# A change to a kernel

A Trainium2 kernel in raw Bass. Each change is traced through the code before it is run; then its result is given, and at the end why.

## The inputs

The reference program's inputs, by name, type and shape:

~~~text
L0_attn_x: float32 [1, 2048, 128]
L0_attn_Wq: float32 [128, 128]
L0_attn_Wk: float32 [128, 128]
L0_attn_Wv: float32 [128, 128]
L0_attn_Wo: float32 [128, 128]
L0_attn_Wf1: float32 [128, 8]
L0_attn_Wf2: float32 [8, 128]
L0_attn_Wg1: float32 [128, 8]
L0_attn_Wg2: float32 [8, 128]
L0_attn_norm_weight: float32 [128]
L0_ffn_gate_w: float32 [8, 128]
L0_ffn_we_gate: float32 [8, 128, 344]
L0_ffn_we_up: float32 [8, 128, 344]
L0_ffn_we_down: float32 [8, 344, 128]
L0_ffn_sw_gate: float32 [128, 344]
L0_ffn_sw_up: float32 [128, 344]
L0_ffn_sw_down: float32 [344, 128]
~~~

## The kernel

This version passes the check below. Parts that the changes do not touch are left out, as marked.

~~~python
from contextlib import ExitStack
import concourse.bass as bass
from concourse import mybir
P = 128
F32 = mybir.dt.float32
F32R = mybir.dt.float32r
I32 = mybir.dt.int32
ALU = mybir.AluOpType
ACT = mybir.ActivationFunctionType
AX_X = mybir.AxisListType.X
CHUNK = 512
TILES = CHUNK // P
EPS = 1e-5
RSQRT_MAGIC = 0x5F3759DF
NEWTON_STEPS = 3
def build(nc, x, Wq, Wk, Wv, Wo, Wf1, Wf2, Wg1, Wg2, norm_weight, gate_w,
          we_gate, we_up, we_down, sw_gate, sw_up, sw_down, out):
    _, TOKENS, E = x.shape
    D = Wf1.shape[1]
    HEADS = E // D
    NE, _, FD = we_gate.shape
    NX = NE + 1
    CHUNKS = TOKENS // CHUNK
    SCALE = float(D) ** -0.5
    ROWS = [(j, min(P, FD - j)) for j in range(0, FD, P)]
    NJ = len(ROWS)
    STEPS = NX * NJ
    LO = 32
    STAGE = 2
    HEAD = 5
    EARLY_AT = {0: [0, 1], 1: [2], 2: [3], 4: [4], 7: [5], 8: [6], 10: [7], 12: [8], 13: [9], 16: [10],
                18: [11], 19: [12], 20: [13]}
    LATE_AT = {1: [14], 2: [15], 3: [16], 5: [17], 6: [18], 8: [19], 9: [20], 11: [21], 12: [22], 15: [23],
               17: [24], 19: [25]}
    END_AT = {STEPS - HEAD + 1: [0], STEPS - HEAD + 2: [1], STEPS - HEAD + 3: [2], STEPS - HEAD + 4: [3]}
    EARLY, LATE = range(0, 14), range(14, 26)
    LATE_STEP = {stage: slot + HEAD for slot, stages in LATE_AT.items() for stage in stages}
    assert E == P and TOKENS % CHUNK == 0 and STEPS % 3 == 0 and NE % 2 == 0
    with ExitStack() as ctx:
        def sb(name, shape, dt=F32):
            return ctx.enter_context(nc.sbuf_tensor(name, shape, dt))
        def bank(name):
            return ctx.enter_context(nc.psum_tensor(name, [P, CHUNK], F32))
        def sem(name):
            return ctx.enter_context(nc.semaphore(name))
        w_out = sb("w_out", [P, E])
        raw_fg1 = sb("raw_fg1", [P, 2, D])
        raw_fg2 = sb("raw_fg2", [D, 2, E])
        raw_route = sb("raw_route", [NE, E])
        norm_w = sb("norm_w", [P, 1])
        raw_gu = sb("raw_gu", [P, STAGE, 2, FD])
        raw_down = sb("raw_down", [P, STAGE, NJ, E])
        proj_hi = sb("proj_hi", [P, 4, E], F32R)
        proj_lo = sb("proj_lo", [P, 4, E], F32R)
        vrep_hi = sb("vrep_hi", [P, D, E], F32R)
        vrep_lo = sb("vrep_lo", [P, D, E], F32R)
        fg1_t = sb("fg1_t", [D, 2, E])
        route_t = sb("route_t", [P, NE])
# ... lines 59 to 63 left out
        head_of = sb("head_of", [P, HEADS])
        head_rows = sb("head_rows", [HEADS, P])
        pick_v = sb("pick_v", [P, D, E], F32R)
        pick_expert = sb("pick_expert", [LO + NE, NE, P], F32R)
        x_res = sb("x_res", [P, TOKENS // P, E])
        stats = sb("stats", [P, TOKENS // P, 6])
        x_mom = sb("x_mom", [P, TOKENS // P, 2])
        x_rs = sb("x_rs", [P, TOKENS // P])
        moments = sb("moments", [P, TILES, 2])
        var_eps = sb("var_eps", [P, TILES * HEADS])
# ... lines 74 to 78 left out
        xn_hi = sb("xn_hi", [P, CHUNK], F32R)
        xn_lo = sb("xn_lo", [P, CHUNK], F32R)
# ... lines 81 to 89 left out
        og = sb("og", [P, CHUNK])
        rs_rows = sb("rs_rows", [HEADS, CHUNK])
        turns = sb("turns", [P, CHUNK])
# ... lines 93 to 110 left out
        h_hi = sb("h_hi", [P, 3, CHUNK], F32R)
        h_lo = sb("h_lo", [P, 3, CHUNK], F32R)
        y_t = sb("y_t", [P, CHUNK])
        y_stats = sb("y_stats", [P, TILES, 6])
        y_mom = sb("y_mom", [P, TILES, 2])
        raw_qkv = y_t[:, 0:3 * E].rearrange("p (w e) -> p w e", w=3)
        pick_expert_f = xs[0:LO + NE].rearrange("p a b -> p (a b)").rearrange("p (e m) -> p e m", e=NE)
        gate_ps = [bank("gate_ps0"), bank("gate_ps1")]
        up_ps = [bank("up_ps0"), bank("up_ps1")]
        y_ps = bank("y_ps")
        w_ps = bank("w_ps")
        a_ps = bank("a_ps")
        o_ps = bank("o_ps")
        a_tok = a_ps[:].rearrange("p (i e) -> p i e", e=E)
        w_tok = w_ps[:].rearrange("p (i e) -> p i e", e=E)
        x_in_landed = [sem(f"x_in_landed{c}") for c in range(CHUNKS)]
        attn_w_landed = sem("attn_w_landed")
        small_w_landed = sem("small_w_landed")
        expert_landed = [sem(f"expert_landed{e}") for e in range(NX)]
        out_stored = sem("out_stored")
        pool_const = sem("pool_const")
        consts_made = sem("consts_made")
        stage_cleared = sem("stage_cleared")
        cw_cleared = sem("cw_cleared")
        keys_made = sem("keys_made")
        small_turned = sem("small_turned")
        small_copied = sem("small_copied")
        fg_composed = sem("fg_composed")
        attn_w_hi = sem("attn_w_hi")
        attn_w_ready = sem("attn_w_ready")
        pick_copied = sem("pick_copied")
# ... lines 142 to 144 left out
        xn_turned = sem("xn_turned")
        xn_hi_made = sem("xn_hi_made")
        xn_lo_made = sem("xn_lo_made")
        qk_projected = sem("qk_projected")
        qk_made = sem("qk_made")
        fg_projected = sem("fg_projected")
        fg_made = sem("fg_made")
        og_made = sem("og_made")
        sq_made = sem("sq_made")
        sq_summed = sem("sq_summed")
# ... lines 155 to 172 left out
        v_spread = sem("v_spread")
        kv_made = sem("kv_made")
        scanned = sem("scanned")
        carried = sem("carried")
        qs_made = sem("qs_made")
# ... lines 178 to 190 left out
        down_done = sem("down_done")
        y_copied = sem("y_copied")
        y_turned = sem("y_turned")
        y_read = sem("y_read")
        x_out_made = sem("x_out_made")
        x_chain = sem("x_chain")
        late_chain = sem("late_chain")
        y_chain = sem("y_chain")
        def atleast(eng, s, value):
            if not (isinstance(value, int) and value <= 0):
                eng.wait_ge(s, value)
        def cols(c):
            return bass.ds(c * CHUNK, CHUNK)
        def ff_cols(c):
            return bass.ds((c % 2) * CHUNK, CHUNK)
        def tile_of(buf, c, i):
            return buf[:, bass.ds(c * TILES + i, 1), :].squeeze(1)
        def tiles(c):
            return bass.ds(c * TILES, TILES)
        def three(out_ap, w_hi, w_lo, v_hi, v_lo, start=True, stop=True):
            nc.tensor.matmul(out_ap, w_hi, v_hi, start=start, stop=False)
            nc.tensor.matmul(out_ap, w_hi, v_lo, start=False, stop=False)
            return nc.tensor.matmul(out_ap, w_lo, v_hi, start=False, stop=stop)
# ... lines 214 to 226 left out
        def program(eng, feed_forward, late, early, end, expert=None, late_counted=None):
            split = 0
            for stage in EARLY:
                early(stage, 0)
                if expert and stage in (1, 3, 11, 12):
                    expert(split)
                    split += 1
            for stage in EARLY:
                if stage + LATE[0] in LATE:
                    late(stage + LATE[0], 0)
                early(stage, 1)
                if expert and stage % 2 == 1 and split < NX:
                    expert(split)
                    split += 1
            if late_counted:
                late_counted()
            for n in range(HEAD):
                feed_forward(n, 0, False)
            with eng.Fori(0, CHUNKS - 2) as c:
                round_of(c, feed_forward, late, early, end)
            round_of(CHUNKS - 2, feed_forward, late, None, end)
            for n in range(HEAD, STEPS):
                feed_forward(n, CHUNKS - 1, False)
            for n in range(2):
                feed_forward(n, CHUNKS, False)
            for stage in range(4):
                end(stage, CHUNKS - 1)
        def spread_bank(c, v):
            return gate_ps[0] if isinstance(c, int) and c < 2 and v % 2 else a_ps
        block = ctx.enter_context(nc.Block())
        @block.sync
        def _(sp):
            def load_expert(n):
                landed = expert_landed[n]
                gate, up, down = ((sw_gate, sw_up, sw_down) if n == 0
                                  else (we_gate[n - 1], we_up[n - 1], we_down[n - 1]))
                s = n % STAGE
                if n >= STAGE:
                    sp.wait_ge(expert_lo, n - STAGE + 1)
                sp.dma_start(raw_gu[:, s, 0, :], gate).then_inc(landed, 16)
                sp.dma_start(raw_gu[:, s, 1, :], up).then_inc(landed, 16)
                if n == 0:
                    sp.wait_ge(stage_cleared, 1)
                whole = FD // P * P
                sp.dma_start(raw_down[:, s, 0:FD // P, :],
                             down[0:whole, :].rearrange("(j p) e -> p j e", p=P)).then_inc(landed, 16)
                sp.dma_start(raw_down[0:FD - whole, s, FD // P, :], down[whole:FD, :]).then_inc(landed, 16)
            x_tok = x[0].rearrange("(i p) e -> p i e", p=P)
            sp.dma_start(x_res[:, 0:TILES, :], x_tok[:, 0:TILES, :]).then_inc(x_in_landed[0], 16)
            for i, w in enumerate((Wq, Wk, Wv)):
                sp.dma_start(raw_qkv[:, i, :], w).then_inc(attn_w_landed, 16)
            load_expert(0)
            for c in range(1, CHUNKS):
                sp.dma_start(x_res[:, c * TILES:(c + 1) * TILES, :],
                             x_tok[:, c * TILES:(c + 1) * TILES, :]).then_inc(x_in_landed[c], 16)
            for n in range(1, NX):
                load_expert(n)
            out_tok = out[0].rearrange("(i p) e -> p i e", p=P)
            with sp.Fori(0, CHUNKS) as c:
                sp.wait_ge(x_out_made, c + 1)
                sp.dma_start(out_tok[:, tiles(c), :], x_res[:, tiles(c), :]).then_inc(out_stored, 16)
            sp.wait_ge(out_stored, 16 * CHUNKS)
        @block.gpsimd
        def _(pool):
# ... lines 291 to 309 left out
            nc.gpsimd.affine_select(out=pick_expert_f, in_=pick_expert_f, compare_op=ALU.not_equal,
                                    fill=1.0, base=-LO, pattern=[[-1, NE], [0, P]],
                                    channel_multiplier=1).then_inc(consts_made, 1)
            nc.gpsimd.memset(raw_down[:], 0.0).then_inc(stage_cleared, 1)
            nc.gpsimd.memset(cw_rows[:].bitcast(F32), 0.0).then_inc(cw_cleared, 1)
            nc.gpsimd.memset(prob[:, :, NE:2 * NE], -1.0)
            nc.gpsimd.memset(keys[:], -1.0).then_inc(keys_made, 1)
            def early(s, c):
                if 5 <= s < 5 + D:
                    v = s - 5
                    pool.wait_ge(scanned, D * c + v + 1)
                    pool.nop(nofuse=True)
                    nc.gpsimd.tensor_copy(carry[:, v:v + 1], state[:, v % 2, CHUNK - 1:CHUNK]).then_inc(carried, 1)
                    pool.wait_ge(qs_hi_made, D * c + v + 1)
                    nc.gpsimd.tensor_tensor(qs_lo[:, v % 2, :], qs[:, v % 2, :], qs_hi[:, v % 2, :].bitcast(F32),
                                            ALU.subtract).then_inc(qs_lo_made, 1)
            def late(s, c):
                pass
            def end(s, c):
                pass
            def feed_forward(n, c, beside):
                if isinstance(c, int) and c == CHUNKS and n == 1:
                    return
                if n >= 1 or not (isinstance(c, int) and c == 0):
                    before = (n - 1) % STEPS
                    pool.wait_ge(h_hi_made, STEPS * c + n)
                    nc.gpsimd.tensor_tensor(h_lo[:, before % 3, :], h[:, before % 2, :],
                                            h_hi[:, before % 3, :].bitcast(F32),
                                            ALU.subtract).then_inc(h_lo_made, 1)
                e, j = divmod(n, NJ)
                if j == 1 and e < NE and not (isinstance(c, int) and c == CHUNKS):
                    pool.wait_ge(xs_hi_made, NE * c + e + 1)
                    nc.gpsimd.tensor_tensor(xs_lo[:, e % 2, :], xs[:, e % 2, :], xs_hi[:, e % 2, :].bitcast(F32),
                                            ALU.subtract).then_inc(xs_lo_made, 1)
            def expert(n):
                pool.wait_ge(expert_hi, n + 1)
                s = n % STAGE
                nc.gpsimd.tensor_tensor(gu_lo[:, n], raw_gu[:, s], gu_hi[:, n].bitcast(F32), ALU.subtract)
                nc.gpsimd.tensor_tensor(down_lo[:, n], raw_down[:, s], down_hi[:, n].bitcast(F32),
                                        ALU.subtract).then_inc(expert_lo, 1)
            program(pool, feed_forward, late, early, end, expert)
        @block.scalar
        def _(act):
            act.dma_start(raw_fg1[:, 0, :], Wf1).then_inc(small_w_landed, 16)
            act.dma_start(raw_fg1[:, 1, :], Wg1).then_inc(small_w_landed, 16)
            act.dma_start(raw_fg2[:, 0, :], Wf2).then_inc(small_w_landed, 16)
            act.dma_start(raw_fg2[:, 1, :], Wg2).then_inc(small_w_landed, 16)
            act.dma_start(raw_route[:], gate_w).then_inc(small_w_landed, 16)
            act.dma_start(norm_w[:], norm_weight.rearrange("(p a) -> p a", a=1)).then_inc(small_w_landed, 16)
            act.dma_start(w_out[:], Wo).then_inc(small_w_landed, 16)
            def copy(dst, src):
                return nc.scalar.activation(dst, src, ACT.Copy)
            def early(s, c):
                if s == 1:
                    act.wait_ge(xn_turned, c + 1)
                    atleast(act, v_spread, D * c)
                    copy(xn_hi[:], a_ps[:]).then_inc(xn_hi_made, 1)
                if s == 2:
                    act.wait_ge(qk_projected, c + 1)
                    atleast(act, qs_made, D * c)
                    nc.scalar.activation(q[:], a_ps[:], ACT.Silu)
                    nc.scalar.activation(k[:], o_ps[:], ACT.Silu).then_inc(qk_made, 1)
                if s == 3:
                    act.wait_ge(fg_projected, c + 1)
                    atleast(act, og_made, c)
                    nc.scalar.activation(f[:], a_ps[:], ACT.Sigmoid)
                    nc.scalar.activation(g[:], o_ps[:], ACT.Sigmoid).then_inc(fg_made, 1)
                if 5 <= s < 5 + D:
                    v = s - 5
                    act.wait_ge(qs_made, D * c + v + 1)
                    atleast(act, qs_summed, D * c + v - 1)
                    copy(qs_hi[:, v % 2, :], qs[:, v % 2, :]).then_inc(qs_hi_made, 1)
            def late(s, c):
                if s == 14:
                    act.wait_ge(og_made, c + 1)
                    atleast(act, logits_made, c)
                    nc.scalar.activation(turns[:], og[:], ACT.Square).then_inc(sq_made, 1)
                if s == 15:
                    act.wait_ge(rs_turned, c + 1)
# ... lines 389 to 404 left out
            def feed_forward(n, c, beside):
# ... lines 406 to 418 left out
                if j == 1 and e < NE:
                    act.wait_ge(xs_made, NE * c + e + 1)
                    atleast(act, up_done, STEPS * c + (NJ * e if e >= 2 else 0))
                    copy(xs_hi[:, e % 2, :], xs[:, e % 2, :]).then_inc(xs_hi_made, 1)
            def end(s, c):
                if s == 0:
                    act.wait_ge(down_done, STEPS * (c + 1))
                    copy(y_t[:], y_ps[:]).then_inc(y_copied, 1)
            def expert(n):
                act.wait_ge(expert_landed[n], 64)
                if n == 0:
                    act.wait_ge(stage_cleared, 1)
                s = n % STAGE
                copy(gu_hi[:, n], raw_gu[:, s])
                copy(down_hi[:, n], raw_down[:, s]).then_inc(expert_hi, 1)
            program(act, feed_forward, late, early, end, expert)
        @block.vector
        def _(dve):
            Y_LINKS = 3 + 1 + 3 * NEWTON_STEPS + 1
            per_chunk = {y_chain: Y_LINKS}
            done = {}
            def link(chain, c, ins):
                done[chain] = done.get(chain, 0) + 1
                ins.then_inc(chain, 1)
                dve.wait_ge(chain, c * per_chunk.get(chain, 0) + done[chain])
            def rsqrt(chain, c, out_ap, n):
                v, y, t, mh = var_eps[:, 0:n], out_ap, newton[:, 0:n], minus_half[:, 0:n]
                nc.vector.tensor_scalar(mh, v, -0.5, None, ALU.mult)
                link(chain, c, nc.vector.tensor_scalar(y.bitcast(I32), v.bitcast(I32), -0.5, float(RSQRT_MAGIC),
                                                       ALU.mult, ALU.add))
                for step in range(NEWTON_STEPS):
                    link(chain, c, nc.vector.tensor_tensor(t, y, y, ALU.mult))
                    link(chain, c, nc.vector.tensor_tensor(t, t, mh, ALU.mult))
                    last = nc.vector.scalar_tensor_tensor(y, t, 1.5, y, ALU.add, ALU.mult)
                    if step < NEWTON_STEPS - 1:
                        link(chain, c, last)
                return last
            def tile_stats(chain, c, src, mom, count=TILES):
                for i in range(count):
                    last = nc.vector.bn_stats(stats[:, i, :], src(i))
                link(chain, c, last)
                dve.nop(nofuse=True)
                for i in range(count):
                    last = nc.vector.bn_aggr(mom[:, i, :], stats[:, i, :])
                link(chain, c, last)
                link(chain, c, nc.vector.tensor_scalar(var_eps[:, 0:count], mom[:, 0:count, 1], EPS, None,
                                                       ALU.add))
            def normalise(dst, src, mean, rstd):
                for i in range(TILES):
                    last = nc.vector.tensor_scalar(dst[:, i, :], src(i), mean(i), rstd(i),
                                                   ALU.subtract, ALU.mult)
                return last
            def mean(i):
                return moments[:, i, 0:1]
            def rstd(i):
                return rs[:, i:i + 1]
            def spread(ap):
                return ap.unsqueeze(2).to_broadcast([P, TILES, NE])
            def early(s, c):
                if s == 0:
                    if isinstance(c, int) and c < 2:
                        at, count = (0, TILES) if c == 0 else (TILES, TOKENS // P - TILES)
                        for landed in x_in_landed[0:1] if c == 0 else x_in_landed[1:]:
                            dve.wait_ge(landed, 16)
                        tile_stats(x_chain, 0, lambda i: x_res[:, at + i, :], x_mom[:, at:at + count, :], count)
                        link(x_chain, 0, rsqrt(x_chain, 0, x_rs[:, at:at + count], count))
                    atleast(dve, xn_turned, c)
                    normalise(xn, lambda i: tile_of(x_res, c, i),
                              lambda i: x_mom[:, bass.ds(c * TILES + i, 1), 0:1].squeeze(1),
                              lambda i: x_rs[:, bass.ds(c * TILES + i, 1)]).then_inc(xn_made, 1)
                if s == 1:
                    dve.wait_ge(xn_hi_made, c + 1)
                    nc.vector.tensor_tensor(xn_lo[:], a_ps[:], xn_hi[:].bitcast(F32),
                                            ALU.subtract).then_inc(xn_lo_made, 1)
                if 4 <= s < 4 + D:
                    v = s - 4
                    if v == 0:
                        dve.wait_ge(qk_made, c + 1)
                        dve.wait_ge(fg_made, c + 1)
                    dve.wait_ge(v_spread, D * c + v + 1)
                    kv = spread_bank(c, v)
                    nc.vector.tensor_tensor(kv[:], kv[:], k[:], ALU.mult).then_inc(kv_made, 1)
                    dve.wait_ge(kv_made, D * c + v + 1)
                    atleast(dve, carried, D * c + v - 1)
                    first_state = 0.0 if isinstance(c, int) and c == 0 else carry[:, v:v + 1]
                    nc.vector.tensor_tensor_scan(state[:, v % 2, :], f[:], kv[:], first_state,
                                                 ALU.mult, ALU.add).then_inc(scanned, 1)
                    dve.wait_ge(scanned, D * c + v + 1)
                    atleast(dve, qs_lo_made, D * c + v - 1)
                    nc.vector.tensor_tensor(qs[:, v % 2, :], state[:, v % 2, :], q[:], ALU.mult).then_inc(qs_made, 1)
                if s == 13:
                    dve.wait_ge(qs_summed, D * c + D)
                    nc.vector.scalar_tensor_tensor(og[:], o_ps[:], SCALE, g[:], ALU.mult,
                                                   ALU.mult).then_inc(og_made, 1)
            def late(s, c):
                def lk(ins):
                    link(late_chain, c, ins)
                if s == 14:
                    dve.wait_ge(sq_summed, c + 1)
                    done[late_chain] = 0
                    lk(nc.vector.tensor_scalar(var_eps[:], w_ps[:, 0:TILES * HEADS], 1.0 / D, EPS,
                                               ALU.mult, ALU.add))
                    rsqrt(late_chain, c, rs[:], TILES * HEADS).then_inc(rs_made, 1)
                if s == 16:
                    dve.wait_ge(rs_spread, c + 1)
                    nc.vector.scalar_tensor_tensor(turns[:], og[:], norm_w[:], w_ps[:], ALU.mult,
                                                   ALU.mult).then_inc(on_made, 1)
                if s == 17:
                    dve.wait_ge(attn_projected, c + 1)
                    tile_stats(late_chain, c, lambda i: w_tok[:, i, :], moments)
                if s == 18:
                    lk(rsqrt(late_chain, c, rs[:, 0:TILES], TILES))
                    normalise(an, lambda i: w_tok[:, i, :], mean, rstd).then_inc(attn_read, 1)
                    dve.wait_ge(attn_read, c + 1)
                    lk(nc.vector.tensor_tensor(x_res[:, tiles(c), :], an[:], x_res[:, tiles(c), :],
# ... lines 534 to 587 left out
            def end(s, c):
                if s == 1:
                    dve.wait_ge(y_turned, c + 1)
                    done[y_chain] = 0
                    tile_stats(y_chain, c, lambda i: a_tok[:, i, :], moments)
                if s == 2:
                    link(y_chain, c, rsqrt(y_chain, c, rs[:, 0:TILES], TILES))
                if s == 3:
                    link(y_chain, c, normalise(an, lambda i: a_tok[:, i, :], mean, rstd))
                    nc.vector.tensor_tensor(x_res[:, tiles(c), :], an[:], x_res[:, tiles(c), :],
                                            ALU.add).then_inc(x_out_made, 1)
            def late_counted():
                per_chunk[late_chain] = done[late_chain]
            dve.wait_ge(attn_w_landed, 48)
            v_cols = raw_qkv[:, 2, :].rearrange("p (h v) -> p v h", v=D).unsqueeze(3).to_broadcast([P, D, HEADS, D])
            vh = vrep_hi[:].rearrange("p v (h k) -> p v h k", k=D)
            vl = vrep_lo[:].rearrange("p v (h k) -> p v h k", k=D)
            nc.vector.tensor_copy(proj_hi[:, 0:2, :], raw_qkv[:, 0:2, :])
            nc.vector.tensor_copy(vh, v_cols).then_inc(attn_w_hi, 1)
            dve.wait_ge(attn_w_hi, 1)
            nc.vector.tensor_tensor(proj_lo[:, 0:2, :], raw_qkv[:, 0:2, :], proj_hi[:, 0:2, :].bitcast(F32),
                                    ALU.subtract)
            nc.vector.tensor_tensor(vl, v_cols, vh.bitcast(F32), ALU.subtract).then_inc(attn_w_ready, 1)
            dve.wait_ge(small_turned, 1)
            nc.vector.tensor_copy(fg1_t[:], a_ps[0:D, 0:2 * E].rearrange("d (g e) -> d g e", g=2))
            nc.vector.tensor_copy(route_t[:], a_ps[:, 2 * E:2 * E + NE]).then_inc(small_copied, 1)
            dve.wait_ge(fg_composed, 1)
            fg = o_ps[:, 0:2 * E].rearrange("p (g e) -> p g e", g=2)
            nc.vector.tensor_copy(proj_hi[:, 2:4, :], fg).then_inc(attn_w_hi, 1)
            dve.wait_ge(attn_w_hi, 2)
            nc.vector.tensor_tensor(proj_lo[:, 2:4, :], fg, proj_hi[:, 2:4, :].bitcast(F32),
                                    ALU.subtract).then_inc(attn_w_ready, 1)
            nc.vector.memset(pick_v[:].bitcast(F32), 0.0).then_inc(pick_copied, 1)
            dve.wait_ge(pick_copied, 1)
            dve.wait_ge(consts_made, 1)
            for v in range(D):
                nc.vector.tensor_copy(pick_v[:, v, :].rearrange("p (h w) -> p h w", w=D)[:, :, v], head_of[:])
            nc.vector.tensor_copy(pick_expert[:], pick_expert_f).then_inc(pick_copied, 1)
            dve.wait_ge(keys_made, 1)
            program(dve, feed_forward, late, early, end, None, late_counted)
        @block.tensor
        def _(pe):
            def turn(dst, src, rows=P):
                return nc.tensor.transpose(dst, src, ident[0:rows, 0:rows])
            def early(s, c):
                if s == 1:
                    pe.wait_ge(xn_made, c + 1)
                    atleast(pe, scanned, D * c)
                    for i in range(TILES):
                        last = turn(a_tok[:, i, :], xn[:, i, :])
                    last.then_inc(xn_turned, 1)
                if s == 2:
                    pe.wait_ge(xn_lo_made, c + 1)
                    if isinstance(c, int):
                        pe.wait_ge(attn_w_ready, 1)
                    three(a_ps[:], proj_hi[:, 0, :], proj_lo[:, 0, :], xn_hi[:], xn_lo[:])
                    atleast(pe, og_made, c)
                    three(o_ps[:], proj_hi[:, 1, :], proj_lo[:, 1, :], xn_hi[:], xn_lo[:]).then_inc(qk_projected, 1)
                if s == 3:
                    if isinstance(c, int):
                        pe.wait_ge(attn_w_ready, 2)
                    pe.wait_ge(qk_made, c + 1)
                    three(a_ps[:], proj_hi[:, 2, :], proj_lo[:, 2, :], xn_hi[:], xn_lo[:])
                    three(o_ps[:], proj_hi[:, 3, :], proj_lo[:, 3, :], xn_hi[:], xn_lo[:]).then_inc(fg_projected, 1)
                if 4 <= s < 4 + D:
                    v = s - 4
                    if v == 0:
                        pe.wait_ge(fg_made, c + 1)
                    ring = 2 if isinstance(c, int) and c < 2 else 1
                    atleast(pe, scanned, D * c + max(v + 1 - ring, 0))
                    three(spread_bank(c, v)[:], vrep_hi[:, v, :], vrep_lo[:, v, :], xn_hi[:],
                          xn_lo[:]).then_inc(v_spread, 1)
                if 6 <= s < 6 + D:
                    v = s - 6
                    if v == 0 and isinstance(c, int):
                        pe.wait_ge(pick_copied, 2)
                    pe.wait_ge(qs_lo_made, D * c + v + 1)
                    nc.tensor.matmul(o_ps[:], pick_v[:, v, :], qs_hi[:, v % 2, :], start=(v == 0), stop=False)
                    nc.tensor.matmul(o_ps[:], pick_v[:, v, :], qs_lo[:, v % 2, :], start=False,
                                     stop=(v == D - 1)).then_inc(qs_summed, 1)
            def late(s, c):
                def xs_read():
                    if not (isinstance(c, int) and c == 0):
                        pe.wait_ge(xs_made, NE * (c - 1) + min(LATE_STEP[s] // NJ + 1, NE))
# ... lines 672 to 722 left out
            def feed_forward(n, c, beside):
# ... lines 724 to 727 left out
                row, r = ROWS[j]
                half = ff_cols(c)
                x_hi, x_lo = ff_hi[:, half], ff_lo[:, half]
                if n == 0:
                    pe.wait_ge(x2_lo_made, c + 1)
                    pe.wait_ge(cw_lo_made, c + 1)
                if j == 0 and isinstance(c, int) and c == 0 or n >= HEAD and j == 0:
                    pe.wait_ge(expert_lo, e + 1)
                if j == 0 and e < NE:
# ... lines 737 to 741 left out
                    nc.tensor.matmul(w_ps[:], pick_expert[:, e, :], cw_rows[:, half],
                                     start=True, stop=True).then_inc(cw_spread, 1)
                atleast(pe, silu_done, STEPS * c + max(n - 1, 0))
                three(gate_ps[n % 2][0:r, :], gu_hi[:, e, 0, row:row + r], gu_lo[:, e, 0, row:row + r],
# ... lines 746 to 758 left out
            def end(s, c):
                if s == 1:
                    pe.wait_ge(y_copied, c + 1)
                    pe.wait_ge(scanned, D * min(c + 3, CHUNKS) if isinstance(c, int) else D * (c + 3))
                    for i in range(TILES):
                        last = turn(a_tok[:, i, :], y_t[:, i * P:(i + 1) * P])
                    last.then_inc(y_turned, 1)
            pe.wait_ge(small_w_landed, 16 * 7)
            pe.wait_ge(consts_made, 1)
            for i in range(2):
                turn(a_ps[0:D, i * E:(i + 1) * E], raw_fg1[:, i, :])
            turn(a_ps[:, 2 * E:2 * E + NE], raw_route[:], NE).then_inc(small_turned, 1)
            pe.wait_ge(small_copied, 1)
            for i in range(2):
                last = nc.tensor.matmul(o_ps[:, i * E:(i + 1) * E], fg1_t[:, i, :], raw_fg2[:, i, :],
                                        start=True, stop=True)
            last.then_inc(fg_composed, 1)
            program(pe, feed_forward, late, early, end)
_INS = ["x", "Wq", "Wk", "Wv", "Wo", "Wf1", "Wf2", "Wg1", "Wg2", "norm_weight"]
_FFN = ["gate_w", "we_gate", "we_up", "we_down", "sw_gate", "sw_up", "sw_down"]
def kernel(**inputs):
# ... lines 780 to 784 left out
    for name in ["L0_attn_" + n for n in _INS] + ["L0_ffn_" + n for n in _FFN]:
        a = np.ascontiguousarray(inputs[name])
        arrays[f"in_{name}"] = a
        args.append(nc.dram_tensor(f"in_{name}", a.shape, mybir.dt.from_np(a.dtype), kind="ExternalInput").ap())
    shape = inputs["L0_attn_x"].shape
    out = nc.dram_tensor("out_0", shape, F32, kind="ExternalOutput").ap()
# ... lines 791 to 794 left out
~~~

## The check

Each version is built for the chip and then run in the instruction-level simulator with its race detector on. The run must end, and the outputs must be finite and agree with the reference within bounds. A version can fail by a data race, a semaphore race, a deadlock, NaN or inf, wrong values, a read of memory that it has not written, or a refusal by the build. The simulator fills memory that was never written with NaN and refuses most reads of bytes that still belong to an earlier tile.

## Change 1, to the kernel above

~~~diff
--- before.py
+++ after.py
@@ -48,6 +48,7 @@
         raw_fg2 = sb("raw_fg2", [D, 2, E])
         raw_route = sb("raw_route", [NE, E])
         norm_w = sb("norm_w", [P, 1])
+        norm_half = sb("norm_half", [P, 1])
         raw_gu = sb("raw_gu", [P, STAGE, 2, FD])
         raw_down = sb("raw_down", [P, STAGE, NJ, E])
         proj_hi = sb("proj_hi", [P, 4, E], F32R)
@@ -111,8 +112,6 @@
         h_hi = sb("h_hi", [P, 3, CHUNK], F32R)
         h_lo = sb("h_lo", [P, 3, CHUNK], F32R)
         y_t = sb("y_t", [P, CHUNK])
-        y_stats = sb("y_stats", [P, TILES, 6])
-        y_mom = sb("y_mom", [P, TILES, 2])
         raw_qkv = y_t[:, 0:3 * E].rearrange("p (w e) -> p w e", w=3)
         pick_expert_f = xs[0:LO + NE].rearrange("p a b -> p (a b)").rearrange("p (e m) -> p e m", e=NE)
         gate_ps = [bank("gate_ps0"), bank("gate_ps1")]
@@ -125,6 +124,7 @@
         w_tok = w_ps[:].rearrange("p (i e) -> p i e", e=E)
         x_in_landed = [sem(f"x_in_landed{c}") for c in range(CHUNKS)]
         attn_w_landed = sem("attn_w_landed")
+        gate_w_landed = sem("gate_w_landed")
         small_w_landed = sem("small_w_landed")
         expert_landed = [sem(f"expert_landed{e}") for e in range(NX)]
         out_stored = sem("out_stored")
@@ -133,8 +133,13 @@
         stage_cleared = sem("stage_cleared")
         cw_cleared = sem("cw_cleared")
         keys_made = sem("keys_made")
-        small_turned = sem("small_turned")
-        small_copied = sem("small_copied")
+        fg1_turned = sem("fg1_turned")
+        fg1_copied = sem("fg1_copied")
+        route_turned = sem("route_turned")
+        route_copied = sem("route_copied")
+        fg_w_hi = sem("fg_w_hi")
+        fg_w_ready = sem("fg_w_ready")
+        pick_cleared = sem("pick_cleared")
         fg_composed = sem("fg_composed")
         attn_w_hi = sem("attn_w_hi")
         attn_w_ready = sem("attn_w_ready")
@@ -145,10 +150,11 @@
         xn_turned = sem("xn_turned")
         xn_hi_made = sem("xn_hi_made")
         xn_lo_made = sem("xn_lo_made")
-        qk_projected = sem("qk_projected")
-        qk_made = sem("qk_made")
-        fg_projected = sem("fg_projected")
-        fg_made = sem("fg_made")
+        kf_projected = sem("kf_projected")
+        kf_made = sem("kf_made")
+        f_made = sem("f_made")
+        qg_projected = sem("qg_projected")
+        qg_made = sem("qg_made")
         og_made = sem("og_made")
         sq_made = sem("sq_made")
         sq_summed = sem("sq_summed")
@@ -191,7 +197,6 @@
         down_done = sem("down_done")
         y_copied = sem("y_copied")
         y_turned = sem("y_turned")
-        y_read = sem("y_read")
         x_out_made = sem("x_out_made")
         x_chain = sem("x_chain")
         late_chain = sem("late_chain")
@@ -199,8 +204,6 @@
         def atleast(eng, s, value):
             if not (isinstance(value, int) and value <= 0):
                 eng.wait_ge(s, value)
-        def cols(c):
-            return bass.ds(c * CHUNK, CHUNK)
         def ff_cols(c):
             return bass.ds((c % 2) * CHUNK, CHUNK)
         def tile_of(buf, c, i):
@@ -228,7 +231,7 @@
             split = 0
             for stage in EARLY:
                 early(stage, 0)
-                if expert and stage in (1, 3, 11, 12):
+                if expert and stage in (0, 1, 3, 13):
                     expert(split)
                     split += 1
             for stage in EARLY:
@@ -251,8 +254,14 @@
                 feed_forward(n, CHUNKS, False)
             for stage in range(4):
                 end(stage, CHUNKS - 1)
+        def roomy(c):
+            return isinstance(c, int) and c < 2
         def spread_bank(c, v):
-            return gate_ps[0] if isinstance(c, int) and c < 2 and v % 2 else a_ps
+            return gate_ps[0] if roomy(c) and v % 2 else a_ps
+        def kf_banks(c):
+            return (gate_ps[1], up_ps[0]) if roomy(c) else (a_ps, o_ps)
+        def qg_banks(c):
+            return (up_ps[1], y_ps) if roomy(c) else (a_ps, o_ps)
         block = ctx.enter_context(nc.Block())
         @block.sync
         def _(sp):
@@ -311,6 +320,7 @@
                                     fill=1.0, base=-LO, pattern=[[-1, NE], [0, P]],
                                     channel_multiplier=1).then_inc(consts_made, 1)
             nc.gpsimd.memset(raw_down[:], 0.0).then_inc(stage_cleared, 1)
+            nc.gpsimd.memset(pick_v[:].bitcast(F32), 0.0).then_inc(pick_cleared, 1)
             nc.gpsimd.memset(cw_rows[:].bitcast(F32), 0.0).then_inc(cw_cleared, 1)
             nc.gpsimd.memset(prob[:, :, NE:2 * NE], -1.0)
             nc.gpsimd.memset(keys[:], -1.0).then_inc(keys_made, 1)
@@ -350,10 +360,10 @@
             program(pool, feed_forward, late, early, end, expert)
         @block.scalar
         def _(act):
-            act.dma_start(raw_fg1[:, 0, :], Wf1).then_inc(small_w_landed, 16)
-            act.dma_start(raw_fg1[:, 1, :], Wg1).then_inc(small_w_landed, 16)
-            act.dma_start(raw_fg2[:, 0, :], Wf2).then_inc(small_w_landed, 16)
-            act.dma_start(raw_fg2[:, 1, :], Wg2).then_inc(small_w_landed, 16)
+            act.dma_start(raw_fg1[:, 0, :], Wf1).then_inc(gate_w_landed, 16)
+            act.dma_start(raw_fg1[:, 1, :], Wg1).then_inc(gate_w_landed, 16)
+            act.dma_start(raw_fg2[:, 0, :], Wf2).then_inc(gate_w_landed, 16)
+            act.dma_start(raw_fg2[:, 1, :], Wg2).then_inc(gate_w_landed, 16)
             act.dma_start(raw_route[:], gate_w).then_inc(small_w_landed, 16)
             act.dma_start(norm_w[:], norm_weight.rearrange("(p a) -> p a", a=1)).then_inc(small_w_landed, 16)
             act.dma_start(w_out[:], Wo).then_inc(small_w_landed, 16)
@@ -365,15 +375,17 @@
                     atleast(act, v_spread, D * c)
                     copy(xn_hi[:], a_ps[:]).then_inc(xn_hi_made, 1)
                 if s == 2:
-                    act.wait_ge(qk_projected, c + 1)
-                    atleast(act, qs_made, D * c)
-                    nc.scalar.activation(q[:], a_ps[:], ACT.Silu)
-                    nc.scalar.activation(k[:], o_ps[:], ACT.Silu).then_inc(qk_made, 1)
+                    act.wait_ge(kf_projected, c + 1)
+                    atleast(act, scanned, D * c)
+                    k_ps, f_ps = kf_banks(c)
+                    nc.scalar.activation(k[:], k_ps[:], ACT.Silu)
+                    nc.scalar.activation(f[:], f_ps[:], ACT.Tanh, scale=0.5).then_inc(kf_made, 1)
                 if s == 3:
-                    act.wait_ge(fg_projected, c + 1)
+                    act.wait_ge(qg_projected, c + 1)
                     atleast(act, og_made, c)
-                    nc.scalar.activation(f[:], a_ps[:], ACT.Sigmoid)
-                    nc.scalar.activation(g[:], o_ps[:], ACT.Sigmoid).then_inc(fg_made, 1)
+                    q_ps, g_ps = qg_banks(c)
+                    nc.scalar.activation(q[:], q_ps[:], ACT.Silu)
+                    nc.scalar.activation(g[:], g_ps[:], ACT.Tanh, scale=0.5).then_inc(qg_made, 1)
                 if 5 <= s < 5 + D:
                     v = s - 5
                     act.wait_ge(qs_made, D * c + v + 1)
@@ -431,9 +443,17 @@
                 s = n % STAGE
                 copy(gu_hi[:, n], raw_gu[:, s])
                 copy(down_hi[:, n], raw_down[:, s]).then_inc(expert_hi, 1)
+            act.wait_ge(attn_w_landed, 48)
+            copy(proj_hi[:, 0:2, :], raw_qkv[:, 0:2, :])
+            copy(vrep_hi[:].rearrange("p v (h k) -> p v h k", k=D),
+                 raw_qkv[:, 2, :].rearrange("p (h v) -> p v h", v=D).unsqueeze(3).to_broadcast([P, D, HEADS, D])
+                 ).then_inc(attn_w_hi, 1)
             program(act, feed_forward, late, early, end, expert)
         @block.vector
         def _(dve):
+            v_cols = raw_qkv[:, 2, :].rearrange("p (h v) -> p v h", v=D).unsqueeze(3).to_broadcast([P, D, HEADS, D])
+            vh = vrep_hi[:].rearrange("p v (h k) -> p v h k", k=D)
+            vl = vrep_lo[:].rearrange("p v (h k) -> p v h k", k=D)
             Y_LINKS = 3 + 1 + 3 * NEWTON_STEPS + 1
             per_chunk = {y_chain: Y_LINKS}
             done = {}
@@ -474,41 +494,60 @@
                 return rs[:, i:i + 1]
             def spread(ap):
                 return ap.unsqueeze(2).to_broadcast([P, TILES, NE])
+            def x_statistics(c, count):
+                at, count = c * TILES, count * TILES
+                for landed in x_in_landed[c:c + count]:
+                    dve.wait_ge(landed, 16)
+                tile_stats(x_chain, 0, lambda i: x_res[:, at + i, :], x_mom[:, at:at + count, :], count)
+                link(x_chain, 0, rsqrt(x_chain, 0, x_rs[:, at:at + count], count))
+            def key_value(c, v):
+                dve.wait_ge(v_spread, D * c + v + 1)
+                kv = spread_bank(c, v)
+                nc.vector.tensor_tensor(kv[:], kv[:], k[:], ALU.mult).then_inc(kv_made, 1)
             def early(s, c):
                 if s == 0:
-                    if isinstance(c, int) and c < 2:
-                        at, count = (0, TILES) if c == 0 else (TILES, TOKENS // P - TILES)
-                        for landed in x_in_landed[0:1] if c == 0 else x_in_landed[1:]:
-                            dve.wait_ge(landed, 16)
-                        tile_stats(x_chain, 0, lambda i: x_res[:, at + i, :], x_mom[:, at:at + count, :], count)
-                        link(x_chain, 0, rsqrt(x_chain, 0, x_rs[:, at:at + count], count))
+                    if isinstance(c, int) and c == 0:
+                        x_statistics(0, 1)
                     atleast(dve, xn_turned, c)
                     normalise(xn, lambda i: tile_of(x_res, c, i),
                               lambda i: x_mom[:, bass.ds(c * TILES + i, 1), 0:1].squeeze(1),
                               lambda i: x_rs[:, bass.ds(c * TILES + i, 1)]).then_inc(xn_made, 1)
+                    if isinstance(c, int) and c == 0:
+                        attention_weights()
                 if s == 1:
                     dve.wait_ge(xn_hi_made, c + 1)
                     nc.vector.tensor_tensor(xn_lo[:], a_ps[:], xn_hi[:].bitcast(F32),
                                             ALU.subtract).then_inc(xn_lo_made, 1)
+                    if isinstance(c, int) and c == 0:
+                        gate_weights()
+                        selectors()
+                if s == 3 and isinstance(c, int) and c == 0:
+                    x_statistics(1, CHUNKS - 1)
                 if 4 <= s < 4 + D:
                     v = s - 4
                     if v == 0:
-                        dve.wait_ge(qk_made, c + 1)
-                        dve.wait_ge(fg_made, c + 1)
-                    dve.wait_ge(v_spread, D * c + v + 1)
+                        dve.wait_ge(kf_made, c + 1)
+                        nc.vector.tensor_scalar(f[:], f[:], 0.5, 0.5, ALU.mult, ALU.add).then_inc(f_made, 1)
+                    if v == 0 or not roomy(c):
+                        key_value(c, v)
+                    if v == 0:
+                        dve.wait_ge(f_made, c + 1)
+                    dve.wait_ge(kv_made, D * c + v + 1)
                     kv = spread_bank(c, v)
-                    nc.vector.tensor_tensor(kv[:], kv[:], k[:], ALU.mult).then_inc(kv_made, 1)
-                    dve.wait_ge(kv_made, D * c + v + 1)
                     atleast(dve, carried, D * c + v - 1)
                     first_state = 0.0 if isinstance(c, int) and c == 0 else carry[:, v:v + 1]
                     nc.vector.tensor_tensor_scan(state[:, v % 2, :], f[:], kv[:], first_state,
                                                  ALU.mult, ALU.add).then_inc(scanned, 1)
+                    if v + 1 < D and roomy(c):
+                        key_value(c, v + 1)
+                    if v == 0:
+                        dve.wait_ge(qg_made, c + 1)
                     dve.wait_ge(scanned, D * c + v + 1)
                     atleast(dve, qs_lo_made, D * c + v - 1)
                     nc.vector.tensor_tensor(qs[:, v % 2, :], state[:, v % 2, :], q[:], ALU.mult).then_inc(qs_made, 1)
                 if s == 13:
                     dve.wait_ge(qs_summed, D * c + D)
-                    nc.vector.scalar_tensor_tensor(og[:], o_ps[:], SCALE, g[:], ALU.mult,
+                    nc.vector.scalar_tensor_tensor(og[:], g[:], 1.0, o_ps[:], ALU.add,
                                                    ALU.mult).then_inc(og_made, 1)
             def late(s, c):
                 def lk(ins):
@@ -516,12 +555,12 @@
                 if s == 14:
                     dve.wait_ge(sq_summed, c + 1)
                     done[late_chain] = 0
-                    lk(nc.vector.tensor_scalar(var_eps[:], w_ps[:, 0:TILES * HEADS], 1.0 / D, EPS,
+                    lk(nc.vector.tensor_scalar(var_eps[:], w_ps[:, 0:TILES * HEADS], (SCALE / 2) ** 2 / D, EPS,
                                                ALU.mult, ALU.add))
                     rsqrt(late_chain, c, rs[:], TILES * HEADS).then_inc(rs_made, 1)
                 if s == 16:
                     dve.wait_ge(rs_spread, c + 1)
-                    nc.vector.scalar_tensor_tensor(turns[:], og[:], norm_w[:], w_ps[:], ALU.mult,
+                    nc.vector.scalar_tensor_tensor(turns[:], og[:], norm_half[:], w_ps[:], ALU.mult,
                                                    ALU.mult).then_inc(on_made, 1)
                 if s == 17:
                     dve.wait_ge(attn_projected, c + 1)
@@ -598,69 +637,94 @@
                                             ALU.add).then_inc(x_out_made, 1)
             def late_counted():
                 per_chunk[late_chain] = done[late_chain]
-            dve.wait_ge(attn_w_landed, 48)
-            v_cols = raw_qkv[:, 2, :].rearrange("p (h v) -> p v h", v=D).unsqueeze(3).to_broadcast([P, D, HEADS, D])
-            vh = vrep_hi[:].rearrange("p v (h k) -> p v h k", k=D)
-            vl = vrep_lo[:].rearrange("p v (h k) -> p v h k", k=D)
-            nc.vector.tensor_copy(proj_hi[:, 0:2, :], raw_qkv[:, 0:2, :])
-            nc.vector.tensor_copy(vh, v_cols).then_inc(attn_w_hi, 1)
-            dve.wait_ge(attn_w_hi, 1)
-            nc.vector.tensor_tensor(proj_lo[:, 0:2, :], raw_qkv[:, 0:2, :], proj_hi[:, 0:2, :].bitcast(F32),
-                                    ALU.subtract)
-            nc.vector.tensor_tensor(vl, v_cols, vh.bitcast(F32), ALU.subtract).then_inc(attn_w_ready, 1)
-            dve.wait_ge(small_turned, 1)
-            nc.vector.tensor_copy(fg1_t[:], a_ps[0:D, 0:2 * E].rearrange("d (g e) -> d g e", g=2))
-            nc.vector.tensor_copy(route_t[:], a_ps[:, 2 * E:2 * E + NE]).then_inc(small_copied, 1)
-            dve.wait_ge(fg_composed, 1)
-            fg = o_ps[:, 0:2 * E].rearrange("p (g e) -> p g e", g=2)
-            nc.vector.tensor_copy(proj_hi[:, 2:4, :], fg).then_inc(attn_w_hi, 1)
-            dve.wait_ge(attn_w_hi, 2)
-            nc.vector.tensor_tensor(proj_lo[:, 2:4, :], fg, proj_hi[:, 2:4, :].bitcast(F32),
-                                    ALU.subtract).then_inc(attn_w_ready, 1)
-            nc.vector.memset(pick_v[:].bitcast(F32), 0.0).then_inc(pick_copied, 1)
-            dve.wait_ge(pick_copied, 1)
-            dve.wait_ge(consts_made, 1)
-            for v in range(D):
-                nc.vector.tensor_copy(pick_v[:, v, :].rearrange("p (h w) -> p h w", w=D)[:, :, v], head_of[:])
-            nc.vector.tensor_copy(pick_expert[:], pick_expert_f).then_inc(pick_copied, 1)
-            dve.wait_ge(keys_made, 1)
+            def attention_weights():
+                dve.wait_ge(attn_w_hi, 1)
+                nc.vector.tensor_tensor(proj_lo[:, 0:2, :], raw_qkv[:, 0:2, :], proj_hi[:, 0:2, :].bitcast(F32),
+                                        ALU.subtract)
+                nc.vector.tensor_tensor(vl, v_cols, vh.bitcast(F32), ALU.subtract).then_inc(attn_w_ready, 1)
+            def gate_weights():
+                dve.wait_ge(fg1_turned, 1)
+                nc.vector.tensor_copy(fg1_t[:], y_ps[0:D, 0:2 * E].rearrange("d (g e) -> d g e", g=2)
+                                      ).then_inc(fg1_copied, 1)
+                dve.wait_ge(fg_composed, 1)
+                fg = o_ps[:, 0:2 * E].rearrange("p (g e) -> p g e", g=2)
+                nc.vector.tensor_copy(proj_hi[:, 2:4, :], fg).then_inc(fg_w_hi, 1)
+                dve.wait_ge(fg_w_hi, 1)
+                nc.vector.tensor_tensor(proj_lo[:, 2:4, :], fg, proj_hi[:, 2:4, :].bitcast(F32),
+                                        ALU.subtract).then_inc(fg_w_ready, 1)
+            def selectors():
+                dve.wait_ge(route_turned, 1)
+                nc.vector.tensor_copy(route_t[:], y_ps[:, 2 * E:2 * E + NE])
+                nc.vector.tensor_scalar(norm_half[:], norm_w[:], SCALE / 2, None, ALU.mult).then_inc(route_copied, 1)
+                dve.wait_ge(consts_made, 1)
+                dve.wait_ge(pick_cleared, 1)
+                for v in range(D):
+                    nc.vector.tensor_copy(pick_v[:, v, :].rearrange("p (h w) -> p h w", w=D)[:, :, v], head_of[:])
+                nc.vector.tensor_copy(pick_expert[:], pick_expert_f).then_inc(pick_copied, 1)
+                dve.wait_ge(route_copied, 1)
+                dve.wait_ge(keys_made, 1)
             program(dve, feed_forward, late, early, end, None, late_counted)
         @block.tensor
         def _(pe):
             def turn(dst, src, rows=P):
                 return nc.tensor.transpose(dst, src, ident[0:rows, 0:rows])
+            def small_weights():
+                pe.wait_ge(gate_w_landed, 16 * 4)
+                for i in range(2):
+                    last = turn(y_ps[0:D, i * E:(i + 1) * E], raw_fg1[:, i, :])
+                last.then_inc(fg1_turned, 1)
+                pe.wait_ge(fg1_copied, 1)
+                for i in range(2):
+                    last = nc.tensor.matmul(o_ps[:, i * E:(i + 1) * E], fg1_t[:, i, :], raw_fg2[:, i, :],
+                                            start=True, stop=True)
+                last.then_inc(fg_composed, 1)
+                pe.wait_ge(small_w_landed, 16 * 3)
+                turn(y_ps[:, 2 * E:2 * E + NE], raw_route[:], NE).then_inc(route_turned, 1)
             def early(s, c):
                 if s == 1:
+                    if isinstance(c, int) and c == 0:
+                        pe.wait_ge(consts_made, 1)
                     pe.wait_ge(xn_made, c + 1)
                     atleast(pe, scanned, D * c)
                     for i in range(TILES):
                         last = turn(a_tok[:, i, :], xn[:, i, :])
                     last.then_inc(xn_turned, 1)
+                    if isinstance(c, int) and c == 0:
+                        small_weights()
                 if s == 2:
                     pe.wait_ge(xn_lo_made, c + 1)
                     if isinstance(c, int):
                         pe.wait_ge(attn_w_ready, 1)
-                    three(a_ps[:], proj_hi[:, 0, :], proj_lo[:, 0, :], xn_hi[:], xn_lo[:])
+                    k_ps, f_ps = kf_banks(c)
+                    if roomy(c):
+                        atleast(pe, kf_made, c)
+                    three(k_ps[:], proj_hi[:, 1, :], proj_lo[:, 1, :], xn_hi[:], xn_lo[:])
+                    if isinstance(c, int):
+                        pe.wait_ge(fg_w_ready, 1)
                     atleast(pe, og_made, c)
-                    three(o_ps[:], proj_hi[:, 1, :], proj_lo[:, 1, :], xn_hi[:], xn_lo[:]).then_inc(qk_projected, 1)
+                    three(f_ps[:], proj_hi[:, 2, :], proj_lo[:, 2, :], xn_hi[:], xn_lo[:]).then_inc(kf_projected, 1)
                 if s == 3:
-                    if isinstance(c, int):
-                        pe.wait_ge(attn_w_ready, 2)
-                    pe.wait_ge(qk_made, c + 1)
-                    three(a_ps[:], proj_hi[:, 2, :], proj_lo[:, 2, :], xn_hi[:], xn_lo[:])
-                    three(o_ps[:], proj_hi[:, 3, :], proj_lo[:, 3, :], xn_hi[:], xn_lo[:]).then_inc(fg_projected, 1)
+                    if roomy(c):
+                        atleast(pe, qg_made, c)
+                    else:
+                        pe.wait_ge(kf_made, c + 1)
+                    q_ps, g_ps = qg_banks(c)
+                    three(q_ps[:], proj_hi[:, 0, :], proj_lo[:, 0, :], xn_hi[:], xn_lo[:])
+                    if isinstance(c, int) and c == 0:
+                        pe.wait_ge(route_copied, 1)
+                    three(g_ps[:], proj_hi[:, 3, :], proj_lo[:, 3, :], xn_hi[:], xn_lo[:]).then_inc(qg_projected, 1)
                 if 4 <= s < 4 + D:
                     v = s - 4
-                    if v == 0:
-                        pe.wait_ge(fg_made, c + 1)
-                    ring = 2 if isinstance(c, int) and c < 2 else 1
+                    if v == 0 and not roomy(c):
+                        pe.wait_ge(qg_made, c + 1)
+                    ring = 2 if roomy(c) else 1
                     atleast(pe, scanned, D * c + max(v + 1 - ring, 0))
                     three(spread_bank(c, v)[:], vrep_hi[:, v, :], vrep_lo[:, v, :], xn_hi[:],
                           xn_lo[:]).then_inc(v_spread, 1)
                 if 6 <= s < 6 + D:
                     v = s - 6
                     if v == 0 and isinstance(c, int):
-                        pe.wait_ge(pick_copied, 2)
+                        pe.wait_ge(pick_copied, 1)
                     pe.wait_ge(qs_lo_made, D * c + v + 1)
                     nc.tensor.matmul(o_ps[:], pick_v[:, v, :], qs_hi[:, v % 2, :], start=(v == 0), stop=False)
                     nc.tensor.matmul(o_ps[:], pick_v[:, v, :], qs_lo[:, v % 2, :], start=False,
@@ -728,6 +792,9 @@
                 row, r = ROWS[j]
                 half = ff_cols(c)
                 x_hi, x_lo = ff_hi[:, half], ff_lo[:, half]
+                if n == 0 and isinstance(c, int) and c == 0:
+                    pe.wait_ge(qg_made, 2)
+                    pe.wait_ge(scanned, 2 * D)
                 if n == 0:
                     pe.wait_ge(x2_lo_made, c + 1)
                     pe.wait_ge(cw_lo_made, c + 1)
@@ -763,16 +830,6 @@
                     for i in range(TILES):
                         last = turn(a_tok[:, i, :], y_t[:, i * P:(i + 1) * P])
                     last.then_inc(y_turned, 1)
-            pe.wait_ge(small_w_landed, 16 * 7)
-            pe.wait_ge(consts_made, 1)
-            for i in range(2):
-                turn(a_ps[0:D, i * E:(i + 1) * E], raw_fg1[:, i, :])
-            turn(a_ps[:, 2 * E:2 * E + NE], raw_route[:], NE).then_inc(small_turned, 1)
-            pe.wait_ge(small_copied, 1)
-            for i in range(2):
-                last = nc.tensor.matmul(o_ps[:, i * E:(i + 1) * E], fg1_t[:, i, :], raw_fg2[:, i, :],
-                                        start=True, stop=True)
-            last.then_inc(fg_composed, 1)
             program(pe, feed_forward, late, early, end)
 _INS = ["x", "Wq", "Wk", "Wv", "Wo", "Wf1", "Wf2", "Wg1", "Wg2", "norm_weight"]
 _FFN = ["gate_w", "we_gate", "we_up", "we_down", "sw_gate", "sw_up", "sw_down"]
~~~

### Trace

1. The hunks in order.
- SBUF: `norm_half` [P,1] added; `y_stats`, `y_mom` removed.
- Semaphores: `small_turned`/`small_copied` become `fg1_turned/fg1_copied/route_turned/route_copied`; `gate_w_landed`, `fg_w_hi`, `fg_w_ready`, `pick_cleared` added; the qk/fg set becomes `kf_*`, `f_made`, `qg_*`; `y_read` and `cols` removed.
- Expert splits move to stages (0, 1, 3, 13).
- `roomy`, `kf_banks`, `qg_banks`: for literal c<2, projections use gate_ps[1], up_ps[0], up_ps[1], y_ps.
- Pool clears `pick_v`.
- ACT: first four small DMAs signal `gate_w_landed`; k, f at stage 2, q, g at stage 3; sigmoids become Tanh(x/2); weight hi copies move here.
- DVE: `x_statistics`, `key_value`, f fix, prefetch, new og formula, weight preparation moved inside stages 0 and 1.
- PE: `small_weights` inside stage 1, new projection order, two waits before the first feed-forward; tail block removed.

2. Arithmetic. f = 0.5·tanh(z/2)+0.5 is sigmoid(z). og is now (g+1)·o = 2·sigmoid·o, where it was SCALE·sigmoid·o; old og = new og·SCALE/2. The variance factor `(SCALE / 2) ** 2 / D` and `norm_half` = norm_w·SCALE/2 both restore it, with EPS unscaled. The printed og readers are Square and the stage 16 product. The values agree up to rounding.

3. Do the split DMA counts match? Four DMAs give 64 on `gate_w_landed`, and PE waits 16*4. Route, norm_w and w_out give 48, and PE waits 16*3. DVE reads `norm_w` after `route_turned`, an increment behind that PE wait. Closed.

4. Start of chunk 0. ACT waits 48, copies proj_hi[0:2] and vrep_hi, then `attn_w_hi`=1. DVE makes xn, then waits 1 and forms the low parts, giving `attn_w_ready`=1. The fourth-rank broadcast view is the one DVE used: partitions plus three free dimensions, within a 4-D pattern. ident is guarded on PE by `consts_made` before its first transpose.

5. PE turns xn into a_ps, then fg1 into y_ps columns 0..255. DVE does xn_lo, waits `fg1_turned`, copies, `fg1_copied`. PE composes in o_ps; DVE reads o_ps while PE transposes the route into y_ps. Those banks differ, so the bank collision rule of the Trainium skill's PSUM page is not touched. Then `route_copied` sits on the norm_half instruction after the y_ps read. VectorE's queue is strict FIFO, and PE waits for that count before g goes into y_ps. f's weights are behind `fg_w_ready`.

6. pick_v: Pool memset signals `pick_cleared`, DVE waits before its eight copies, and `pick_copied` now reaches 1, which is what PE's stage 6 wants. All printed waits for it are lowered. norm_half is awaited through `route_copied` before any stage 16.

7. In `x_statistics`, is `count` overwritten before the slice? `at, count = c * TILES, count * TILES` comes first, so chunk 0 waits on x_in_landed[0:4], more chunks than it needs. Could that hang? SP issues x chunk 0, qkv, load_expert(0) (waits only `stage_cleared`, from Pool's opening), then all remaining x loads; `expert_lo` is awaited first for n=2, afterwards. So it is only slower. The second call slices [1:large], which covers all the rest.

8. The moved statistics share var_eps, newton and minus_half with late(14,0), but now come wholly before it on DVE; links on `x_chain` continue with literal counts. early(0,1) reads x_rs after its last link.

9. Buffer reuse on ACT. Stage 2 writes k and f after `scanned` ≥ D·c: with D=8 and c=1 that is 8, and the last scan waited for kv_made 8, so k is free as well. q and g wait `og_made` ≥ c, which follows `qs_summed`, hence the last qs. xn_hi still waits `v_spread`.

10. Banks for c=0, 1. k at c=1 waits `kf_made` 1, q at c=1 waits `qg_made` 1, so ACT has read the old contents. a_ps for spread v=0 comes after PE waited `xn_lo_made`. o_ps is started at stage 6 after `og_made` c and `fg_w_ready`. For symbolic c the a_ps/o_ps pair is guarded by `kf_made` c+1 and `qg_made` c+1 before spread or pick writes them.

11. Prefetch, c=0. v=0: kv(0), scan 0, then `key_value(c, 1)` wants v_spread 2; PE spread 1 at stage 5 wants scanned 0. Spread 2 into a_ps wants scanned 1, and its old reader is scan 0. Middle, v=4: kv(5) wants v_spread 6; PE spread 5 wants scanned 4, which is met, and the pick before it is v=2, needing qs 2, issued long before. Last, v=7: no prefetch. The wait for kv_made 8·c+v+1 comes when exactly that many are issued. The f write is behind `f_made` before the scan.

12. Does the prefetch close a cycle at c=1? DVE in early(4,1) waits v_spread 10, which PE issues in early(5,1) after late(19,0). That would hang only if PE's late(19,0) needs DVE's late(19,0). Those PE lines are left out. In the printed stages PE precedes DVE within a stage (sq_summed→14, rs_spread→16, attn_projected→17), with PE consuming the previous stage. ACT's part of stage 19 precedes its early(5,1), so its qs wait does not enter the loop. Nothing printed forms a cycle.

13. Expert splits: expert 2 after stage 3 wants landed[2], hence expert_lo 1, from Pool's expert(0) after stage 0. Expert 3 at stage 13 wants expert_lo 2. The first-pass total stays four, so the count still matches.

14. First feed-forward: gate_ps[1], up_ps and y_ps were read by ACT up to qg_made 2; gate_ps[0] by DVE up to scanned 16. PE waits for both at n=0, c=0. Steady-state late work runs beside feed-forward, so its banks should not overlap these; its PE lines are left out.

15. Operands: og takes g from SBUF and o_ps from PSUM, a single PSUM tensor input. Pool touches only SBUF. Removed names have no printed use; lines left out cannot be judged. SBUF shrinks.

16. Weighing: no fault is established. The riskiest new access is the projection into y_ps over the route transpose, closed by `pe.wait_ge(route_copied, 1)`, and for feed-forward by `pe.wait_ge(qg_made, 2)`. A remaining doubt is the prefetch against unseen late stages. The forecast is a pass.

Verdict before the run: it passes the check (chance of passing: 80 in 100).

### Result

The version passed the check.

## Why change 1 passed

A near version failed with a data race:

~~~text
PsumBankConflict: PSUM bank conflict (core 0): DVE READ(y_ps) and the earlier PE WRITE(y_ps) both use PSUM bank 4, partitions 0-31, and nothing orders them: the earlier instruction is PE instruction #7 and engine DVE is only synchronized with PE instructions through #6.
Prior Instruction I-3160 :  PE Matmult wait:S[small_w_landed]>=48 out=[dt.float32@y_ps_set+256:[[512, 128], [1, 8]]] in=[dt.float32@ident_set:[[128, 8], [1, 8]], dt.float32@raw_route_set:[[128, 8], [1, 128]]] start_tensor_calc=True stop_tensor_calc=True is_transpose=True tile_size=(32, 128) tile_position=(0, 0)  update:S[route_turned]++1
[cut]
~~~

From that version to this one:

~~~diff
--- before.py
+++ after.py
@@ -674,6 +674,4 @@
                     last = turn(y_ps[0:D, i * E:(i + 1) * E], raw_fg1[:, i, :])
                 last.then_inc(fg1_turned, 1)
-                pe.wait_ge(small_w_landed, 16 * 3)
-                turn(y_ps[:, 2 * E:2 * E + NE], raw_route[:], NE).then_inc(route_turned, 1)
                 pe.wait_ge(fg1_copied, 1)
                 for i in range(2):
@@ -681,4 +679,6 @@
                                             start=True, stop=True)
                 last.then_inc(fg_composed, 1)
+                pe.wait_ge(small_w_landed, 16 * 3)
+                turn(y_ps[:, 2 * E:2 * E + NE], raw_route[:], NE).then_inc(route_turned, 1)
             def early(s, c):
                 if s == 1:
~~~

The tightest place is bank `y_ps` in the start-up of chunk 0. PE transposes fg1 into columns 0 to 255, DVE copies them to `fg1_t`, and PE then transposes the route into the 8 columns from 256. The columns are disjoint but the bank is one. The deciding rule comes from the message and agrees with the Trainium skill's PSUM page: a PE write and a VectorE read in one bank and 32-partition quadrant must be ordered, even at different columns.

In this version the route `turn` stands after `pe.wait_ge(fg1_copied, 1)`. That count is raised by DVE's copy out of `y_ps`, so the read is over before the write starts. PE then runs beside DVE's reads of `o_ps`, another bank. DVE's later route read waits on `route_turned`, and `route_copied` keeps the g projection off `y_ps` until that read is done.

The near version put the route `turn` before that wait. DVE had waited only for `fg1_turned`, which the earlier transposes raise. The message says this: DVE is synchronised through PE instruction #6, and the write is #7, `y_ps_set+256`, updating `route_turned`. The DVE reader is not printed; it is likely the `fg1_t` copy, since the route copy waits on `route_turned`.

On a chip. No chip run of this version is shown, and a pass in the simulator leaves that open.

The trace in hindsight. The forecast was right. Step 5 decided it: it walks "waits `fg1_turned`, copies, `fg1_copied`" and only then reaches the route transpose, which is the order that matters. It tests the bank rule on the `o_ps` read only and never sets the fg1 read of `y_ps` against the route write, the pair that raced in the near version. Step 16 names the later use of `y_ps` instead. Steps 12 and 14 rest partly on left-out PE lines; the pass shows the prefetch does not deadlock in the simulated run and that no bank conflict was reported there.

To carry over. When one PSUM bank holds two small results at different columns in one 32-partition quadrant, check that each later PE write into the bank and the other engine's read of the earlier columns are ordered, whichever comes first, not merely that the columns are disjoint.
